# A change to a kernel

A Trainium2 kernel in raw Bass. Each change is traced through the code before it is run; then its result is given, and at the end why.

## The inputs

The reference program's inputs, by name, type and shape:

~~~text
x: float32 [32, 64, 256]
ctx_1024: float32 [32, 64, 128]
fside_BxSx2_0: float32 [32, 64, 2]
L0_xattn_Wq: float32 [256, 256]
L0_xattn_Wkv: float32 [128, 512]
L0_xattn_Wout: float32 [256, 256]
L0_xattn_bout: float32 [256]
L0_ffn_W1: float32 [1024, 256]
L0_ffn_b1: float32 [1024]
L0_ffn_W2: float32 [256, 1024]
L0_ffn_b2: float32 [256]
L0_ffn_s_act1: float32 [1]
L0_ffn_s_act2: float32 [1]
~~~

## The kernel

This version passes the check below. Parts that the changes do not touch are left out, as marked.

~~~python
import numpy as np
BATCH, SEQ, DIM, CTX = 32, 64, 256, 128
HEADS = 32
HD = DIM // HEADS
FFN = 1024
TOK = BATCH * SEQ
P = 128
TILES = TOK // P
GROUPS = 4
HG = HEADS // GROUPS
WIDE = 512
WT = WIDE // P
NWIDE = TOK // WIDE
CHUNK = 256
NCHUNK = TOK // CHUNK
KD = DIM // P
FT = FFN // P
HP = HEADS // 2
VC = HD + 1
AVN = 2 * 2 * VC
def _build(nc, t):
    import concourse.bass as bass
    from concourse import mybir
    f32, f16, bf16 = mybir.dt.float32, mybir.dt.float16, mybir.dt.bfloat16
    ALU = mybir.AluOpType
    ACT = mybir.ActivationFunctionType
    AX = mybir.AxisListType
    ReduceOp = bass.bass_isa.ReduceOp
    EPS = 1e-5
    ROUND = 1.5 * 2.0 ** 23
    SMIN, SMAX = -8.0, 7.0
    UMAX = 15.0
    QOFF = 128.0
    I32 = 2.0 ** 31
    FREQ = (1.0, float(np.float32(10000.0) ** np.float32(-0.5)))
    TWO_PI_HI = 6.28125
    TWO_PI_LO = float(2 * np.pi - 6.28125)
    PI_IN = 3.1415925
    SM_SCALE = float(1.0 / np.sqrt(HD).astype(np.float32))
    def sb(name, shape, dt=f32):
        return nc.alloc_sbuf_tensor(name, shape, dt)
    def sem(name):
        return nc.alloc_semaphore(name)
# ... lines 44 to 64 left out
    w1f = trig_or_ffn[:, 0:4 * WIDE]
    w2f = sb("w2f", [P, 4 * WIDE])
    w1q, w2q = (rot_or_w[:, i * 2 * WIDE:(i + 1) * 2 * WIDE].bitcast(bf16).rearrange("p (k n) -> p k n", k=k)
                for i, k in ((0, KD), (1, FT)))
    bout = sb("bout", [1, DIM])
    boutp = sb("boutp", [1, 3, DIM], bf16)
    bout_rows = sb("bout_rows", [3, DIM], bf16)
    b1 = sb("b1", [P, FT])
    b2 = sb("b2", [1, DIM])
# ... lines 74 to 101 left out
    nmax = sb("nmax", [P, 2, HEADS])
    mrow = sb("mrow", [HEADS, 2, P], f16)
    mgrp = sb("mgrp", [P, 2, HG, P], f16)
    ones = sb("ones", [P, SEQ], f16)
    p32 = ctx_or_p32[:, :].rearrange("p (g n) -> p g n", g=GROUPS)
# ... lines 107 to 110 left out
    on = trigT_or_o[:, 0:DIM].rearrange("p (s h d) -> p s h d", h=HP, s=2)
    oT = trigT_or_o[:, DIM:2 * DIM].rearrange("p (e s q) -> p e s q", s=2, e=2)
    rs = sb("rs", [P, TILES])
    rnd = sb("rnd", [P, 2])
    hq = [b.bitcast(bf16).rearrange("p (f t) -> p f t", f=FT) for b in (trig_or_ffn[:, 0:TOK], hl_or_h[:, :])]
    xq = trig_or_ffn[:, TOK:TOK + WT * DIM].rearrange("p (n d) -> p n d", n=WT)
# ... lines 117 to 122 left out
    sc = sb("sc", [P, 16])
    SW, ISW, C12, IC12, IS12, UA = (sc[:, 2 * i:2 * i + 2] for i in range(6))
    b1i = sb("b1i", [P, FT])
    b1u = sb("b1u", [P, FT])
# ... lines 127 to 132 left out
    qk_scr = nc.dram_tensor("qk_scr", [2 * GROUPS, HG, 16, TOK], f16).ap()
    ksw_scr = nc.dram_tensor("ksw_scr", [GROUPS, P, TOK], f16).ap()
    ps = nc.alloc_psum_tensor("ps", [P, 8, 512], f32)
    ld_ctx0, ld_wk, ld_wq = sem("ld_ctx0"), sem("ld_wk"), sem("ld_wq")
    ld_pos, ld_ctx, ld_x0, ld_x, ld_wv, ld_misc, ld_wf = (
        sem("ld_" + n) for n in ("pos", "ctx", "x0", "x", "wv", "misc", "wf"))
    ld_id = sem("ld_id")
    dch, dch2 = sem("dve_chain"), sem("pool_chain")
    bn_ok, ag_ok = sem("bn_ok"), sem("ag_ok")
    rs_ok, xqa_ok, xqb_ok = sem("rs_ok"), sem("xqa_ok"), sem("xqb_ok")
    trig_arg, trig_ok, trigT_ps, trigT_sb, tab_ps, tab_sb = (
        sem(n) for n in ("trig_arg", "trig_ok", "trigT_ps", "trigT_sb", "tab_ps", "tab_sb"))
    v_ps, vhi_ok, vlo_ok = sem("v_ps"), sem("vhi_ok"), sem("vlo_ok")
    consts_ok = sem("consts_ok")
    var_ok, rstd_ok, nmr_ok, xln_ok, xT_ps, xT_sb = (
        sem(n) for n in ("var_ok", "rstd_ok", "nmr_ok", "xln_ok", "xT_ps", "xT_sb"))
    proj_ps = [sem("q_ps"), sem("k_ps")]
    prod_half, rot_half = sem("prod_half"), sem("rot_half")
    hi_ok = [sem("qhi_ok"), sem("khi_ok")]
    lo_ok = [sem("qlo_ok"), sem("klo_ok")]
    scr_ok = [sem(f"scr{n}_ok") for n in range(NWIDE)]
    zeros_ok = sem("zeros_ok")
    ld_max = [sem("ld_max0"), sem("ld_max1")]
    ld_main = [sem("ld_main0"), sem("ld_main1")]
    s_ps, s_red = sem("s_ps"), sem("s_red")
    m_ps, m_sb, m_row = sem("m_ps"), sem("m_sb"), sem("m_row")
    st_ps, exp_ok, phi_ok, plo_ok = sem("st_ps"), sem("exp_ok"), sem("phi_ok"), sem("plo_ok")
    vm_ok = sem("vm_ok")
    av_ps, on_ok, rd_ok = sem("av_ps"), sem("on_ok"), sem("rd_ok")
    ot_ps, ot_sb = sem("ot_ps"), sem("ot_sb")
    wo_ps, x1_ok = sem("wo_ps"), sem("x1_ok")
    bout_ok, ld_bout, ld_rows = sem("bout_ok"), sem("ld_bout"), sem("ld_rows")
    wm_ok, wma_ok, isw_ok, wr_ok, wu_ok, wq_ok, bu_ok = (
        sem(n) for n in ("wm_ok", "wma_ok", "isw_ok", "wr_ok", "wu_ok", "wq_ok", "bu_ok"))
    ld_w2, st_ok = sem("ld_w2"), sem("st_ok")
    r2_ps, r2_read, r2_ok, r2_ld = sem("r2_ps"), sem("r2_read"), sem("r2_ok"), sem("r2_ld")
    var2_ok, rstd2_ok, xq_ok, xqT_ps, xqT_sb = (
        sem(n) for n in ("var2_ok", "rstd2_ok", "xq_ok", "xqT_ps", "xqT_sb"))
    h_ps, h_sb, h_ok, y_ps, y_ok = (sem(n) for n in ("h_ps", "h_sb", "h_ok", "y_ps", "y_ok"))
    out_ok = [sem("out0_ok"), sem("out1_ok")]
    x_tiles = t["x"].rearrange("(n p) d -> p n d", p=P)
    out_tiles = t["out"].rearrange("(n p) d -> p n d", p=P)
    ds = bass.ds
    LD_MISC = 16 * 5
    STORES = 16 * 4
    MAX_LOADS, MAIN_LOADS = 16 * (HG + 1), 16 * (HG + 2)
    TAIL = TILES // 4
    ZERO_PARTS = 4
    TABLE_BANKS = (0, 1, 2, 3)
    PARTS2 = ((0, TILES - WT), (TILES - WT, TILES))
    def lagged(it, j, lag):
        if j >= lag:
            return None if isinstance(it, int) and it == TAIL else (it, j - lag)
        return None if isinstance(it, int) and it == 0 else (it - 1, j - lag + 4)
    with nc.Block() as block:
        @block.sync
        def _(sp):
# ... lines 190 to 195 left out
            sp.dma_start(ctxT[:, WIDE:TOK], t["ctxT"][:, WIDE:TOK]).then_inc(ld_ctx, 16)
            sp.dma_start(w2f.rearrange("p (k n) -> p k n", k=FT),
                         t["w2"].rearrange("(k p) n -> p k n", p=P)).then_inc(ld_w2, 16)
            sp.dma_start(bout[:, :], t["bout"].rearrange("(a n) -> a n", a=1)).then_inc(ld_bout, 16)
# ... lines 200 to 205 left out
            def store_scratch(n):
                tok = slice(n * WIDE, (n + 1) * WIDE)
                for w in (1, 0):
                    sp.wait_ge(hi_ok[w], n + 1)
                    sp.wait_ge(lo_ok[w], n + 1)
                    sp.dma_start(qk_scr[w * GROUPS:(w + 1) * GROUPS].rearrange("g h (i x) t -> (g h i) x t", x=4)[:, :, tok],
                                 hl[n][w].rearrange("p e a t -> p (e a) t")).then_inc(scr_ok[n], 16)
                    if w:
                        for a in range(2):
                            sp.dma_start(ksw_scr.rearrange("g (r e a) t -> (g r) e a t", e=2, a=2)[:, :, 1 - a, tok],
                                         hl[n][1][:, :, a, :]).then_inc(scr_ok[n], 16)
            q_scr, k_scr = qk_scr[0:GROUPS], qk_scr[GROUPS:]
            def load_max_operands(tok0, b):
                tk = ds(tok0, CHUNK)
                for h in range(HG):
                    sp.dma_start(qk[16 * h:16 * h + 16, b, GROUPS:, h, :],
                                 k_scr[:, h].rearrange("g r t -> r g t")[:, :, tk]).then_inc(ld_max[b], 16)
                sp.dma_start(qst[:, b, :, :], q_scr.rearrange("g h r t -> (h r) g t")[:, :, tk]
                             ).then_inc(ld_max[b], 16)
            def load_main_operands(tok0, b):
                tk = ds(tok0, CHUNK)
                for h in range(HG):
                    sp.dma_start(qk[16 * h:16 * h + 16, b, 0:GROUPS, h, :],
                                 q_scr[:, h].rearrange("g r t -> r g t")[:, :, tk]).then_inc(ld_main[b], 16)
                sp.dma_start(kst[:, b, :, :], k_scr.rearrange("g h r t -> (h r) g t")[:, :, tk]
                             ).then_inc(ld_main[b], 16)
                sp.dma_start(ksw[:, b, :, :], ksw_scr.rearrange("g r t -> r g t")[:, :, tk]
                             ).then_inc(ld_main[b], 16)
            store_scratch(0)
            store_scratch(1)
            sp.wait_ge(scr_ok[0], STORES)
            sp.wait_ge(zeros_ok, 3)
            load_max_operands(0, 0)
            sp.wait_ge(scr_ok[1], STORES)
            load_main_operands(0, 0)
            store_scratch(2)
            sp.wait_ge(prod_half, 4 * NWIDE)
            sp.dma_start(w1f.rearrange("p (k n) -> p k n", k=KD),
                         t["w1"].rearrange("(k p) n -> p k n", p=P)).then_inc(ld_wf, 16)
            store_scratch(3)
            sp.wait_ge(bout_ok, 3)
            for i in range(3):
                sp.dma_start(bout_rows[i:i + 1, :], boutp[0:1, i, :]).then_inc(ld_rows, 16)
            def max_row(it, j):
                sp.wait_ge(m_sb, 4 * it + j + 1)
                sp.dma_start(mgrp[0:P:32, j % 2, :, :], mrow[:, j % 2, :]).then_inc(m_row, 16)
            def loads(it, last):
                max_row(it, 0)
                if isinstance(it, int) and it == 0:
                    sp.wait_ge(zeros_ok, 3 + ZERO_PARTS)
                    load_max_operands(CHUNK, 1)
                load_main_operands(it * 4 * P + CHUNK, 1)
                max_row(it, 1)
                if not last:
                    load_max_operands(it * 4 * P + 2 * CHUNK, 0)
                max_row(it, 2)
                if not last:
                    load_main_operands(it * 4 * P + 2 * CHUNK, 0)
                max_row(it, 3)
                if not last:
                    load_max_operands(it * 4 * P + 3 * CHUNK, 1)
            loads(0, False)
            sp.wait_ge(scr_ok[2], STORES)
            sp.wait_ge(scr_ok[3], STORES)
            with sp.Fori(1, NCHUNK // 2 - 1) as it:
                loads(it, False)
            loads(NCHUNK // 2 - 1, True)
            sp.wait_ge(r2_ok, 3)
            for i in range(3):
                sp.dma_start(r2rows[i:i + 1, :], r2p[0:1, i, :]).then_inc(r2_ld, 16)
            for n in range(NWIDE):
                for b in range(2):
                    sp.wait_ge(y_ok, 2 * n + b + 1)
                    tl = n * WT + 2 * b
                    sp.dma_start(out_tiles[:, tl:tl + 2, :], outt[:, n % 2, 2 * b:2 * b + 2, :]
                                 ).then_inc(out_ok[n % 2], 16)
            for o in out_ok:
                sp.wait_ge(o, 16 * NWIDE)
        @block.gpsimd
        def _(pool):
            pool.memset(mhalf[:, :], -0.5).then_inc(consts_ok, 1)
            pool.memset(neg128[:, :], -QOFF).then_inc(consts_ok, 1)
            pool.memset(ones3[:, :], 1.0).then_inc(consts_ok, 1)
            pool.memset(rnd[:, 0:1], ROUND).then_inc(consts_ok, 1)
            pool.memset(rnd[:, 1:2], -ROUND).then_inc(consts_ok, 1)
            pool.memset(ones[:, :], 1.0).then_inc(zeros_ok, 1)
            pool.memset(qk[:, 0, 0:GROUPS, :, :].bitcast(f32), 0.0).then_inc(zeros_ok, 1)
            def rstd1(part, first, last):
                pool.wait_ge(var_ok, part + 1)
                nc.gpsimd.tensor_tensor(rstd[:, first:last], ve[:, first:last], mhalf[:, first:last],
                                        ALU.pow).then_inc(rstd_ok, 1)
            def max_of_weights(i, count):
                pool.wait_ge(wm_ok, count)
                pool.wait_ge(rstd_ok, 2)
                nc.gpsimd.partition_all_reduce(wmaxa[:, i:i + 1], wmax[:, i:i + 1], P, ReduceOp.absmax
                                               ).then_inc(wma_ok, 1)
                pool.wait_ge(wma_ok, count)
            def clear_part(i):
                size = 2 * GROUPS // ZERO_PARTS
                pool.memset(qk[:, 1, i * size:(i + 1) * size, :, :].bitcast(f32), 0.0).then_inc(zeros_ok, 1)
            def rotate(n):
                for o, w in enumerate((1, 0)):
                    for h, op in enumerate((ALU.subtract, ALU.add)):
                        pool.wait_ge(prod_half, 4 * n + 2 * o + h + 1)
                        nc.gpsimd.tensor_tensor(rot[w][:, h * WIDE:(h + 1) * WIDE], prod[:, 2 * h, :],
                                                prod[:, 2 * h + 1, :], op).then_inc(rot_half, 1)
                if n < 2:
                    clear_part(ZERO_PARTS - 2 + n)
                if n == NWIDE - 1:
                    pool.wait_ge(xT_ps, KD * NWIDE)
                    pool.memset(xln_or_v[:, :], 0.0).then_inc(dch2, 1)
                pool.wait_ge(hi_ok[0], n + 1)
                nc.gpsimd.tensor_tensor(hl[n][0][:, :, 1, :], rot[0].rearrange("p (e t) -> p e t", e=2),
                                        hl[n][0][:, :, 0, :], ALU.subtract).then_inc(lo_ok[0], 1)
            pool.wait_ge(consts_ok, 5)
            rstd1(0, 0, WT)
            pool.memset(qk[:, 0, GROUPS:, :, :].bitcast(f32), 0.0).then_inc(zeros_ok, 1)
            for i in range(ZERO_PARTS - 2):
                clear_part(i)
            rstd1(1, WT, TILES)
            for n in range(NWIDE):
                rotate(n)
            pool.wait_ge(dch2, 1)
            pool.wait_ge(lo_ok[0], NWIDE)
            for b in range(2):
                v = vmov[64 * b:64 * b + 64, :, 0, :].rearrange("p u (h s e c) -> p u h s e c", s=2, e=2, c=VC)
                for u in range(2):
                    pool.memset(v[:, u, :, b, :, HD], 1.0).then_inc(dch2, 1)
            pool.wait_ge(dch2, 5)
            max_of_weights(1, 1)
            def low_part(it, ph):
                for g in range(GROUPS):
                    pool.wait_ge(phi_ok, GROUPS * (4 * it + ph) + g + 1)
                    cols = slice(512 * g, 512 * g + 512)
                    nc.gpsimd.tensor_tensor(p_lo[:, ph % 2, cols], p32[:, g, :], p_hi[:, ph % 2, cols],
                                            ALU.subtract).then_inc(plo_ok, 1)
            low_part(0, 0)
            low_part(0, 1)
            pool.wait_ge(plo_ok, 2 * GROUPS)
            max_of_weights(0, 2)
            low_part(0, 2)
            with pool.Fori(1, TAIL) as it:
                for j in range(4):
                    low_part(*lagged(it, j, 1))
            def rstd2(part):
                first, last = PARTS2[part]
                pool.wait_ge(var2_ok, part + 1)
                nc.gpsimd.tensor_tensor(rstd[:, first:last], ve[:, first:last], mhalf[:, first:last],
                                        ALU.pow).then_inc(rstd2_ok, 1)
            rstd2(0)
            low_part(TAIL - 1, 3)
            rstd2(1)
        @block.scalar
        def _(act):
            act.dma_start(ident[:, :], t["ident"]).then_inc(ld_id, 16)
# ... lines 361 to 364 left out
            nc.scalar.activation(trig[:, :], y8[:, :], ACT.Sin).then_inc(trig_ok, 1)
            def v_high(r):
                act.wait_ge(v_ps, r + 1)
                nc.scalar.activation(v_hi[:, r * WT:(r + 1) * WT, :].rearrange("p n d -> p (n d)"),
                                     ps[:, 6:8, :].rearrange("p b n -> p (b n)"), ACT.Copy).then_inc(vhi_ok, 1)
            def xT_copy(n):
                for k in range(KD):
                    act.wait_ge(xT_ps, KD * n + k + 1)
                    nc.scalar.activation(xT[:, k, ds(n * WIDE, WIDE)], ps[:, k, :], ACT.Copy).then_inc(xT_sb, 1)
            def norm1(n):
                if isinstance(n, int) and n < 2:
                    act.wait_ge(nmr_ok, n + 1)
                if not (isinstance(n, int) and n == 0):
                    act.wait_ge(xT_ps, KD * n)
                for i in range(WT):
                    ins = nc.scalar.activation(
                        xln[:, i, :], x_sb[:, ds(n * WT + i, 1), :].rearrange("p o d -> p (o d)"), ACT.Identity,
                        scale=rstd[:, ds(n * WT + i, 1)], bias=nmr[:, ds(n * WT + i, 1)])
                ins.then_inc(xln_ok, 1)
            def high_part(n, w):
                act.wait_ge(rot_half, 4 * n + 4 - 2 * w)
                if n == NWIDE - 1:
                    act.wait_ge(scr_ok[0], STORES)
                nc.scalar.activation(hl[n][w][:, :, 0, :], rot[w].rearrange("p (e t) -> p e t", e=2),
                                     ACT.Copy).then_inc(hi_ok[w], 1)
            norm1(0)
            xT_copy(0)
            act.wait_ge(trigT_ps, 1)
            nc.scalar.activation(trigT[:, :], ps[0:24, 2:4, :].bitcast(bf16).rearrange("p b n -> p (b n)"),
                                 ACT.Copy).then_inc(trigT_sb, 1)
            for i in range(8):
                act.wait_ge(tab_ps, i + 1)
                nc.scalar.activation(cs[:, i // 4, (i % 4) * WIDE:(i % 4 + 1) * WIDE],
                                     ps[:, TABLE_BANKS[i % 4], :], ACT.Copy).then_inc(tab_sb, 1)
            norm1(1)
            v_high(0)
            for n in range(NWIDE):
                high_part(n, 1)
                if n + 1 < NWIDE:
                    xT_copy(n + 1)
                high_part(n, 0)
                if n + 1 < NWIDE:
                    v_high(n + 1)
                if n + 2 < NWIDE:
                    norm1(n + 2)
            def weight_round():
                act.wait_ge(isw_ok, 1)
                nc.scalar.activation(w2f[:, :], w2f[:, :], ACT.Identity, scale=ISW[:, 1:2], bias=rnd[:, 0:1]
                                     ).then_inc(wr_ok, 1)
                act.wait_ge(wr_ok, 1)
                for w in range(2):
                    act.wait_ge(lo_ok[w], NWIDE)
                nc.scalar.activation(w2q.rearrange("p k n -> p (k n)"), w2f[:, :], ACT.Identity,
                                     bias=rnd[:, 1:2]).then_inc(wu_ok, 1)
            def exps(it, ph, gs):
                p = 4 * it + ph
                for g in gs:
                    act.wait_ge(st_ps, GROUPS * p + g + 1)
                    if not (isinstance(it, int) and p < 1):
                        act.wait_ge(plo_ok, GROUPS * (p - 1) + g + 1)
                    nc.scalar.activation(p32[:, g, :], ps[:, 2 + g % 2, :], ACT.Exp, scale=SM_SCALE
                                         ).then_inc(exp_ok, 1)
            def high_probs(it, ph, gs):
                p = 4 * it + ph
                for g in gs:
                    act.wait_ge(exp_ok, GROUPS * p + g + 1)
                    if isinstance(it, int) and p == 0 and g == 0:
                        act.wait_ge(scr_ok[2], STORES)
                    if not (isinstance(it, int) and p < 2) and g == 0:
                        act.wait_ge(av_ps, 2 * (p - 1))
                    nc.scalar.activation(p_hi[:, ph % 2, 512 * g:512 * g + 512], p32[:, g, :], ACT.Copy
                                         ).then_inc(phi_ok, 1)
            def v_copy(it, j):
                if isinstance(it, int) and 4 * it + j < 1:
                    act.wait_ge(dch2, 5)
                    act.wait_ge(vlo_ok, NWIDE)
                if not (isinstance(it, int) and 4 * it + j < 2):
                    act.wait_ge(av_ps, 2 * (4 * it + j - 1))
                for b in range(2):
                    for part, v in ((0, v_hi), (1, v_lo)):
                        dst = vmov[64 * b:64 * b + 64, j % 2, part, :].rearrange(
                            "p (h s e c) -> p h s e c", s=2, e=2, c=VC)[:, :, b, :, 0:HD]
                        src = v[64 * b:64 * b + 64, ds(it * 4 + j, 1), :].rearrange(
                            "p o (h e c) -> p (o h) e c", e=2, c=HD)
                        last = nc.scalar.activation(dst, src, ACT.Copy)
                last.then_inc(vm_ok, 1)
            def max_copy(it, ph):
                p = 4 * it + ph
                act.wait_ge(m_ps, p + 1)
                if not (isinstance(it, int) and p < 2):
                    act.wait_ge(m_row, 16 * (p - 1))
                nc.scalar.activation(mrow[:, ph % 2, :], ps[0:HEADS, 6, 256:384], ACT.Copy).then_inc(m_sb, 1)
            def oT_copy(it, ph):
                p = 4 * it + ph
                act.wait_ge(ot_ps, p + 1)
                if not (isinstance(it, int) and p < 1):
                    act.wait_ge(wo_ps, p)
                nc.scalar.activation(oT.rearrange("p e s q -> p s e q"),
                                     ps[:, 6, 0:256].rearrange("p (s e q) -> p s e q", s=2, e=2),
                                     ACT.Copy).then_inc(ot_sb, 1)
            def step(it, j):
                l, m, tail = lagged(it, j, 1), lagged(it, j, 3), isinstance(it, int) and it == TAIL
                if l:
                    v_copy(*l)
                if l:
                    exps(*l, (0, 1,))
                if l:
                    high_probs(*l, (0,))
                if m:
                    oT_copy(*m)
                if l:
                    high_probs(*l, (1,))
                if l:
                    exps(*l, (2,))
                if not tail:
                    max_copy(it, j)
                if l:
                    high_probs(*l, (2,))
                if l:
                    exps(*l, (3,))
                if l:
                    high_probs(*l, (3,))
                if isinstance(it, int) and it == 0:
                    if j == 0:
                        weight_round()
            for j in range(4):
                step(0, j)
            with act.Fori(1, TAIL) as it:
                for j in range(4):
                    step(it, j)
            def xqT_copy(n):
                act.wait_ge(xqT_ps, n + 1)
                if n > 1:
                    act.wait_ge(h_ps, FT * (n - 1))
                nc.scalar.activation(xqT[n % 2][:, :, :].rearrange("p k t -> p (k t)"), ps[:, 0, :].bitcast(bf16),
                                     ACT.Copy).then_inc(xqT_sb, 1)
            def hidden(n):
                for f in range(FT):
                    act.wait_ge(h_ps, FT * n + f + 1)
                    if f == 0 and n > 1:
                        act.wait_ge(y_ps, 2 * (n - 1))
                    nc.scalar.activation(hq[n % 2][:, f, :], ps[:, 1 + f % 4, :], ACT.Identity, scale=UA[:, 0:1],
                                         bias=b1u[:, f:f + 1]).then_inc(h_sb, 1)
                    if f == 5 and n and n + 1 < NWIDE:
                        xqT_copy(n + 1)
# ... lines 510 to 519 left out
        def _(dve):
            V = nc.vector
            chain = [0]
            def link(ins):
                chain[0] += 1
                ins.then_inc(dch, 1)
                dve.wait_ge(dch, chain[0])
# ... lines 527 to 539 left out
            def row_stats(tile):
                V.bn_stats(bnst[:, ds(tile, 1), :].rearrange("p o s -> p (o s)"),
                           x_sb[:, ds(tile, 1), :].rearrange("p o d -> p (o d)")).then_inc(bn_ok, 1)
            def variance(part, first, last, rows, done):
                dve.wait_ge(bn_ok, rows)
                b, m, v = bnst[:, first:last, :], mv[:, first:last, :], ve[:, first:last]
                V.tensor_tensor(m[:, :, 1], b[:, :, 1], b[:, :, 4], ALU.subtract)
                V.tensor_tensor(m[:, :, 0], b[:, :, 1], b[:, :, 4], ALU.add)
# ... lines 548 to 556 left out
            def three_parts(row, parts, done):
                for i in range(3):
                    V.tensor_copy(parts[:, i, :], row).then_inc(done, 1)
                    dve.wait_ge(done, i + 1)
                    if i < 2:
                        link(V.tensor_tensor(row, row, parts[:, i, :], ALU.subtract))
            def mean_over_deviation(part, first, last):
                dve.wait_ge(rstd_ok, part + 1)
                V.scalar_tensor_tensor(out=nmr[:, first:last], in0=mv[:, first:last, 0], scalar=-1.0,
                                       in1=rstd[:, first:last], op0=ALU.mult, op1=ALU.mult).then_inc(nmr_ok, 1)
            def v_low(r):
                dve.wait_ge(vhi_ok, r + 1)
                V.tensor_tensor(v_lo[:, r * WT:(r + 1) * WT, :].rearrange("p n d -> p (n d)"),
                                ps[:, 6:8, :].rearrange("p b n -> p (b n)"),
                                v_hi[:, r * WT:(r + 1) * WT, :].rearrange("p n d -> p (n d)"),
                                ALU.subtract).then_inc(vlo_ok, 1)
            def k_low(n):
                dve.wait_ge(hi_ok[1], n + 1)
                V.tensor_tensor(hl[n][1][:, :, 1, :], rot[1].rearrange("p (e t) -> p e t", e=2),
                                hl[n][1][:, :, 0, :], ALU.subtract).then_inc(lo_ok[1], 1)
            def weight_max(i):
                dve.wait_ge((ld_wf, ld_w2)[i], 16)
                V.tensor_reduce(wmax[:, i:i + 1], (w1f, w2f[:, :])[i], AX.X, ALU.max,
                                apply_absolute_value=True).then_inc(wm_ok, 1)
            def weight_scale(i):
                dve.wait_ge(wma_ok, 2 - i)
                link(V.tensor_scalar(SW[:, i:i + 1], wmaxa[:, i:i + 1], 1.0 / SMAX, None, ALU.mult))
                V.reciprocal(ISW[:, i:i + 1], SW[:, i:i + 1]).then_inc(isw_ok, 1)
            def biases():
                dve.wait_ge(ld_misc, LD_MISC)
# ... lines 587 to 597 left out
            def weight_round():
                link(V.tensor_scalar(w1f, w1f, ISW[:, 0:1], ROUND, ALU.mult, ALU.add))
                V.tensor_scalar(w1q.rearrange("p k n -> p (k n)"), w1f, ROUND, SMIN, ALU.subtract, ALU.max
                                ).then_inc(wu_ok, 1)
            def weight_clip(i):
                dve.wait_ge(wu_ok, 2 - i)
                q = (w1q, w2q)[i].rearrange("p k n -> p (k n)")
                V.tensor_scalar(q, q, SMIN, SMAX, ALU.max, ALU.min).then_inc(wq_ok, 1)
            def products(n, w):
                o = 1 - w
                if True:
                    dve.wait_ge(proj_ps[w], n + 1)
                    for h in range(2):
                        if not (isinstance(n, int) and n == 0 and o == 0):
                            dve.wait_ge(rot_half, 4 * n + 2 * o + h - 1)
                        for eo, trg in ((0, h), (1, 1 - h)):
                            ins = V.tensor_tensor(prod[:, 2 * h + eo, :], ps[:, 2 + 2 * w + eo, :],
                                                  cs[:, trg, ds(n * WIDE, WIDE)], ALU.mult)
                        ins.then_inc(prod_half, 1)
            dve.wait_ge(ld_x0, 16)
            for i in range(WT):
                row_stats(i)
            variance(0, 0, WT, WT, var_ok)
            tr = trig[:, :].rearrange("p (n j) -> p n j", j=8)
            dve.wait_ge(trig_ok, 1)
            link(V.tensor_copy(trig3[:, :, 0:8], tr))
            link(V.tensor_tensor(tr, tr, trig3[:, :, 0:8], ALU.subtract))
            link(V.tensor_copy(trig3[:, :, 8:16], tr))
            link(V.tensor_tensor(tr, tr, trig3[:, :, 8:16], ALU.subtract))
            V.tensor_copy(trig3[:, :, 16:24], tr).then_inc(trig_ok, 1)
            mean_over_deviation(0, 0, WT)
            dve.wait_ge(ld_id, 32)
            V.tensor_copy(sel16[:, :], sel[:, :]).then_inc(consts_ok, 1)
            V.tensor_copy(ident16[:, :], ident[:, :]).then_inc(consts_ok, 1)
            dve.wait_ge(ld_x, 16)
            with dve.Fori(1, NWIDE) as n:
                for i in range(WT):
                    row_stats(n * WT + i)
            variance(1, WT, TILES, TILES, var_ok)
            dve.wait_ge(tab_sb, 8)
            for n in range(NWIDE):
                products(n, 1)
                if n == 0:
                    mean_over_deviation(1, WT, TILES)
                v_low(n)
                if n == 2:
                    dve.wait_ge(ld_bout, 16)
                    three_parts(bout[:, :], boutp, bout_ok)
                if n == 3:
                    weight_max(1)
                products(n, 0)
                k_low(n)
            def reduces(it, ph, gs):
                p = 4 * it + ph
                for g in gs:
                    dve.wait_ge(s_ps, GROUPS * p + g + 1)
                    V.tensor_reduce(nmax[:, ph % 2, HG * g:HG * g + HG],
                                    ps[:, g % 2, :].rearrange("p (h k) -> p h k", k=SEQ), AX.X, ALU.max,
                                    negate=True).then_inc(s_red, 1)
            def normalise(it, ph):
                p = 4 * it + ph
                dve.wait_ge(av_ps, 2 * (p + 1))
                for e in range(2):
                    av = ps[64 * e:64 * e + 64, 4:6, 0:HP // 2 * AVN].rearrange(
                        "p b (h e c) -> p b h e c", e=2, c=VC)[:, :, :, e, :]
                    V.reciprocal(rden[64 * e:64 * e + 64, :].rearrange("p (b h) -> p b h", b=2),
                                 av[:, :, :, HD]).then_inc(rd_ok, 1)
                dve.wait_ge(rd_ok, 2 * (p + 1))
                if not (isinstance(it, int) and p < 1):
                    dve.wait_ge(ot_ps, p)
                for e in range(2):
                    for q in range(2):
                        av = ps[64 * e:64 * e + 64, 4:6, 0:HP // 2 * AVN].rearrange(
                            "p b (h s e c) -> p b h s e c", s=2, e=2, c=VC)[:, :, :, q, e, :]
                        rd = rden[64 * e:64 * e + 64, :].rearrange("p (b h s) -> p b h s", b=2, s=2)[:, :, :, q]
                        ins = V.tensor_tensor(
                            on[64 * e:64 * e + 64, q, :, :].rearrange("p (b h) d -> p b h d", b=2),
                            av[:, :, :, 0:HD], rd.unsqueeze(3).to_broadcast([64, 2, HP // 2, HD]), ALU.mult)
                ins.then_inc(on_ok, 1)
            def residual(it, ph):
                p = 4 * it + ph
                dve.wait_ge(wo_ps, p + 1)
                xt = x_sb[:, ds(p, 1), :].rearrange("p o d -> p (o d)")
                V.tensor_tensor(xt, ps[:, 7, 0:DIM], xt, ALU.add).then_inc(x1_ok, 1)
            def step(it, j):
                tail = isinstance(it, int) and it == TAIL
                if (m := lagged(it, j, 3)):
                    normalise(*m)
                if tail and j == 1:
                    norm2_factors(0)
                    norm2(0)
                if not tail:
                    reduces(it, j, (0, 1))
                if (l := lagged(it, j, 4)):
                    residual(*l)
                if not tail:
                    reduces(it, j, (2, 3))
                if isinstance(it, int) and it == 0:
                    if j == 0:
                        weight_scale(1)
                    if j == 1:
                        weight_max(0)
                    if j == 2:
                        weight_clip(1)
                    if j == 3:
                        weight_scale(0)
                        biases()
                if (m := lagged(it, j, 4)):
                    dve.wait_ge(x1_ok, 4 * m[0] + m[1] + 1)
                    row_stats(4 * m[0] + m[1])
                if isinstance(it, int) and it == TAIL:
                    after_tail_step(j)
            def norm2_factors(part):
                first, last = PARTS2[part]
                dve.wait_ge(rstd2_ok, part + 1)
                V.tensor_scalar(rs[:, first:last], rstd[:, first:last], IS12[:, 0:1], None, ALU.mult).then_inc(rs_ok, 1)
            def norm2(n):
                dve.wait_ge(rs_ok, 1 if n < NWIDE - 1 else 2)
                for i in range(WT):
                    tl = n * WT + i
                    ins = V.tensor_scalar(xq[:, i, :], x_sb[:, tl, :], mv[:, tl, 0:1], rs[:, tl:tl + 1],
                                          ALU.subtract, ALU.mult)
                ins.then_inc(xqa_ok, 1)
                if n:
                    dve.wait_ge(xqT_ps, n)
# ... lines 723 to 726 left out
            def clip_hidden(n, fs):
                for f in fs:
                    dve.wait_ge(h_sb, FT * n + f + 2)
                    h = hq[n % 2][:, f:f + 2, :]
                    V.tensor_scalar(h, h, QOFF, QOFF + UMAX, ALU.max, ALU.min).then_inc(h_ok, 1)
            def finish(n, b):
                dve.wait_ge(y_ps, 2 * n + b + 1)
                if b == 0 and n > 1:
                    dve.wait_ge(out_ok[n % 2], 32 * (n // 2))
                V.scalar_tensor_tensor(
                    out=outt[:, n % 2, 2 * b:2 * b + 2, :].rearrange("p n d -> p (n d)"),
                    in0=ps[:, 5 + b, :], scalar=C12[:, 1:2],
                    in1=x_sb[:, n * WT + 2 * b:n * WT + 2 * b + 2, :].rearrange("p n d -> p (n d)"),
                    op0=ALU.mult, op1=ALU.add).then_inc(y_ok, 1)
            def constant_row():
                dve.wait_ge(r2_ps, 1)
                V.tensor_tensor(r2[:, :], ps[0:1, 1, 0:DIM], b2i[:, :], ALU.add).then_inc(r2_read, 1)
# ... lines 744 to 775 left out
        def _(pe):
            T = nc.tensor
            def v_round(r):
                if r:
                    pe.wait_ge(vhi_ok, r)
                    pe.wait_ge(vlo_ok, r)
                for i in range(WT):
                    tl = r * WT + i
                    ins = T.matmul(ps[:, 6 + i // 2, (i % 2) * DIM:(i % 2 + 1) * DIM],
                                   ctxT[:, tl * P:(tl + 1) * P], wv[:, :], start=True, stop=True)
                ins.then_inc(v_ps, 1)
            def x_transposes(n):
                pe.wait_ge(xln_ok, n + 1)
                if not (isinstance(n, int) and n == 0):
                    pe.wait_ge(xT_sb, KD * n)
                for k in range(KD):
                    for i in range(WT):
                        ins = T.transpose(ps[:, k, i * P:(i + 1) * P], xln[:, i, k * P:(k + 1) * P], ident[:, :])
                    ins.then_inc(xT_ps, 1)
            def project_k(n):
                if n:
                    pe.wait_ge(prod_half, 4 * n - 2)
                for eo in range(2):
                    ins = T.matmul(ps[:, 4 + eo, :], wk[:, eo * P:(eo + 1) * P],
                                   ctxT[:, n * WIDE:(n + 1) * WIDE], start=True, stop=True)
                ins.then_inc(proj_ps[1], 1)
            def project_q(n):
                if n:
                    pe.wait_ge(prod_half, 4 * n)
                pe.wait_ge(xT_sb, KD * (n + 1))
                for eo in range(2):
                    for k in range(KD):
                        ins = T.matmul(ps[:, 2 + eo, :], wq[:, k, eo * P:(eo + 1) * P],
                                       xT[:, k, n * WIDE:(n + 1) * WIDE], start=(k == 0), stop=(k == KD - 1))
                ins.then_inc(proj_ps[0], 1)
# ... lines 811 to 833 left out
            for n in range(1, NWIDE):
# ... lines 835 to 837 left out
                project_q(n)
            def max_logits(it, ph, gs):
                p, b = 4 * it + ph, ph // 2
                if gs[0] == 0:
                    pe.wait_ge(ld_max[b], MAX_LOADS * (it + 1))
                for g in gs:
                    if not (isinstance(it, int) and GROUPS * p + g < 2):
                        pe.wait_ge(s_red, GROUPS * p + g - 1)
                    for s in range(2):
                        c = (ph % 2) * P + s * SEQ
                        ins = T.matmul(ps[64 * s:64 * s + 64, g % 2, :], qst[:, b, g, c:c + SEQ],
                                       qk[:, b, GROUPS + g, :, c:c + SEQ], start=True, stop=True)
                    ins.then_inc(s_ps, 1)
            def logits(it, ph, gs):
                p, b = 4 * it + ph, ph // 2
                if gs[0] == 0:
                    pe.wait_ge(ld_main[b], MAIN_LOADS * (it + 1))
                for g in gs:
                    if not (isinstance(it, int) and GROUPS * p + g < 2):
                        pe.wait_ge(exp_ok, GROUPS * p + g - 1)
                    for st, mo in ((kst, qk), (ksw, qk)):
                        for s in range(2):
                            c = (ph % 2) * P + s * SEQ
                            T.matmul(ps[64 * s:64 * s + 64, 2 + g % 2, :], st[:, b, g, c:c + SEQ],
                                     mo[:, b, g, :, c:c + SEQ], start=(st is kst), stop=False)
                if gs[0] == 0:
                    pe.wait_ge(m_row, 16 * (p + 1))
                for g in gs:
                    R = slice(32 * g, 32 * g + 1)
                    for s in range(2):
                        ins = T.matmul(ps[64 * s:64 * s + 64, 2 + g % 2, :], ones[R, :],
                                       mgrp[R, ph % 2, :, s * SEQ:s * SEQ + SEQ], start=False, stop=True)
                    ins.then_inc(st_ps, 1)
            def max_transpose(it, ph):
                p = 4 * it + ph
                pe.wait_ge(s_red, GROUPS * (p + 1))
                if not (isinstance(it, int) and p < 3):
                    pe.wait_ge(ot_sb, p - 2)
                T.transpose(ps[0:HEADS, 6, 256:384], nmax[:, ph % 2, :], ident[:, :]).then_inc(m_ps, 1)
            def attend(it, ph, half):
                p = 4 * it + ph
                if half == 0:
                    pe.wait_ge(vm_ok, p + 1)
                    if not (isinstance(it, int) and p < 1):
                        pe.wait_ge(on_ok, p)
                pe.wait_ge(plo_ok, GROUPS * p + 2 * half + 2)
                for hp in range(HP // 2 * half, HP // 2 * (half + 1)):
                    out = ps[:, 4 + hp // 8, (hp % 8) * AVN:(hp % 8 + 1) * AVN]
                    for i, (pr, part) in enumerate(((p_hi, 0), (p_hi, 1), (p_lo, 0))):
                        ins = T.matmul(out, pr[:, ph % 2, hp * P:(hp + 1) * P],
                                       vmov[:, ph % 2, part, hp * AVN:(hp + 1) * AVN],
                                       start=(i == 0), stop=(i == 2))
                    if hp % 8 == 7:
                        ins.then_inc(av_ps, 1)
            def o_transposes(it, ph, copied):
                p = 4 * it + ph
                pe.wait_ge(on_ok, p + 1)
                pe.wait_ge(m_sb, copied)
                if not (isinstance(it, int) and p < 1):
                    pe.wait_ge(ot_sb, p)
                for s in range(2):
                    ins = T.transpose(ps[:, 6, s * P:(s + 1) * P], on[:, s, :, :].rearrange("p h d -> p (h d)"), ident[:, :])
                ins.then_inc(ot_ps, 1)
            def out_project(it, ph):
                p = 4 * it + ph
                pe.wait_ge(ot_sb, p + 1)
                if isinstance(it, int) and p == 0:
                    pe.wait_ge(ld_misc, LD_MISC)
                    pe.wait_ge(ld_rows, 48)
                if not (isinstance(it, int) and p < 1):
                    pe.wait_ge(x1_ok, p)
                for e in range(2):
                    T.matmul(ps[:, 7, 0:DIM], oT[:, e, :, :].rearrange("p s q -> p (s q)"), wo[:, e, :],
                             start=(e == 0), stop=False)
                ins = T.matmul(ps[:, 7, 0:DIM], ones3[:, :], bout_rows[:, :], start=False, stop=True)
                ins.then_inc(wo_ps, 1)
            def step(it, j):
                tail = isinstance(it, int) and it == TAIL
                l, a, o, w = (lagged(it, j, lag) for lag in (1, 2, 3, 4))
                if not tail:
                    max_logits(it, j, (0, 1,))
                if w:
                    out_project(*w)
                if a:
                    attend(*a, 0)
                if not tail:
                    max_logits(it, j, (2, 3,))
                if l:
                    logits(*l, (0, 1,))
                if o:
                    o_transposes(*o, TILES if tail else 4 * it + j)
                if a:
                    attend(*a, 1)
                if l:
                    logits(*l, (2,))
                if l:
                    logits(*l, (3,))
                if not tail:
                    max_transpose(it, j)
            for j in range(4):
                step(0, j)
            with pe.Fori(1, TAIL) as it:
                for j in range(4):
                    step(it, j)
            def constant_row():
                pe.wait_ge(wq_ok, 1)
                for f in range(FT):
                    ins = T.matmul(ps[0:1, 1, 0:DIM], neg128[:, :], w2q[:, f, :], start=(f == 0), stop=(f == FT - 1))
                ins.then_inc(r2_ps, 1)
            def xq_transposes(n):
                pe.wait_ge(xq_ok, n + 1)
                if n:
                    pe.wait_ge(xqT_sb, n)
                for k in range(KD):
                    for i in range(WT):
                        c = k * WIDE + i * P
                        ins = T.transpose(ps[:, 0, :].bitcast(bf16)[:, c:c + P], xq16[:, i, k * P:(k + 1) * P],
                                          ident16[:, :])
                ins.then_inc(xqT_ps, 1)
            def ffn1(n, f):
                if f == 0:
                    pe.wait_ge(xqT_sb, n + 1)
                if n or f > 3:
                    pe.wait_ge(h_sb, FT * n + f - 3)
                for k in range(KD):
                    ins = T.matmul(ps[:, 1 + f % 4, :], w1q[:, k, f * P:(f + 1) * P], xqT[n % 2][:, k, :],
                                   start=(k == 0), stop=(k == KD - 1))
                ins.then_inc(h_ps, 1)
# ... lines 966 to 999 left out
def kernel(**inputs):
# ... lines 1001 to 1030 left out
    for name, v in lay.items():
        v = np.ascontiguousarray(v)
        arrays[f"in_{name}"] = v
        t[name] = nc.dram_tensor(f"in_{name}", v.shape, _mybir.dt.from_np(v.dtype), kind="ExternalInput").ap()
    t["out"] = nc.dram_tensor("out_y", (TOK, DIM), _mybir.dt.float32, kind="ExternalOutput").ap()
# ... lines 1036 to 1039 left out
~~~

## The check

Each version is built for the chip and then run in the instruction-level simulator with its race detector on. The run must end, and the outputs must be finite and agree with the reference within bounds. A version can fail by a data race, a semaphore race, a deadlock, NaN or inf, wrong values, a read of memory that it has not written, or a refusal by the build. The simulator fills memory that was never written with NaN and refuses most reads of bytes that still belong to an earlier tile. The race detector takes semaphore waits and drains, with what follows from them, as order. Queue order serves between TensorE's matmuls and transposes, except in the row-tile case below; on another engine it does not order a compute instruction's write after an earlier compute instruction's read, whatever the distance. It also counts as data races, when nothing orders them, two engines on one PSUM bank and 32-partition quadrant, reads included; two matmuls from different row tiles of one tiling mode into one bank and quadrant; and two Pool instructions in which different Q7 cores both read or both write the same 16 partitions, the cores being counted from each operand's start partition. A wait on an engine's compute instruction covers its earlier compute instructions. Most reads of SBUF or PSUM bytes last written under another tensor's name are refused, padding included.

## Change 1, to the kernel above

~~~diff
--- before.py
+++ after.py
@@ -243,19 +243,23 @@
             sp.dma_start(w1f.rearrange("p (k n) -> p k n", k=KD),
                          t["w1"].rearrange("(k p) n -> p k n", p=P)).then_inc(ld_wf, 16)
             store_scratch(3)
-            sp.wait_ge(bout_ok, 3)
-            for i in range(3):
-                sp.dma_start(bout_rows[i:i + 1, :], boutp[0:1, i, :]).then_inc(ld_rows, 16)
             def max_row(it, j):
                 sp.wait_ge(m_sb, 4 * it + j + 1)
                 sp.dma_start(mgrp[0:P:32, j % 2, :, :], mrow[:, j % 2, :]).then_inc(m_row, 16)
             def loads(it, last):
+                first = isinstance(it, int) and it == 0
                 max_row(it, 0)
-                if isinstance(it, int) and it == 0:
+                if first:
                     sp.wait_ge(zeros_ok, 3 + ZERO_PARTS)
                     load_max_operands(CHUNK, 1)
+                    max_row(0, 1)
                 load_main_operands(it * 4 * P + CHUNK, 1)
-                max_row(it, 1)
+                if first:
+                    sp.wait_ge(bout_ok, 3)
+                    for i in range(3):
+                        sp.dma_start(bout_rows[i:i + 1, :], boutp[0:1, i, :]).then_inc(ld_rows, 16)
+                else:
+                    max_row(it, 1)
                 if not last:
                     load_max_operands(it * 4 * P + 2 * CHUNK, 0)
                 max_row(it, 2)
@@ -325,6 +329,8 @@
             rstd1(1, WT, TILES)
             for n in range(NWIDE):
                 rotate(n)
+                if n == 1:
+                    max_of_weights(1, 1)
             pool.wait_ge(dch2, 1)
             pool.wait_ge(lo_ok[0], NWIDE)
             for b in range(2):
@@ -332,7 +338,6 @@
                 for u in range(2):
                     pool.memset(v[:, u, :, b, :, HD], 1.0).then_inc(dch2, 1)
             pool.wait_ge(dch2, 5)
-            max_of_weights(1, 1)
             def low_part(it, ph):
                 for g in range(GROUPS):
                     pool.wait_ge(phi_ok, GROUPS * (4 * it + ph) + g + 1)
@@ -396,8 +401,8 @@
                 act.wait_ge(tab_ps, i + 1)
                 nc.scalar.activation(cs[:, i // 4, (i % 4) * WIDE:(i % 4 + 1) * WIDE],
                                      ps[:, TABLE_BANKS[i % 4], :], ACT.Copy).then_inc(tab_sb, 1)
+            v_high(0)
             norm1(1)
-            v_high(0)
             for n in range(NWIDE):
                 high_part(n, 1)
                 if n + 1 < NWIDE:
@@ -407,10 +412,10 @@
                     v_high(n + 1)
                 if n + 2 < NWIDE:
                     norm1(n + 2)
+            act.wait_ge(isw_ok, 1)
+            nc.scalar.activation(w2f[:, :], w2f[:, :], ACT.Identity, scale=ISW[:, 1:2], bias=rnd[:, 0:1]
+                                 ).then_inc(wr_ok, 1)
             def weight_round():
-                act.wait_ge(isw_ok, 1)
-                nc.scalar.activation(w2f[:, :], w2f[:, :], ACT.Identity, scale=ISW[:, 1:2], bias=rnd[:, 0:1]
-                                     ).then_inc(wr_ok, 1)
                 act.wait_ge(wr_ok, 1)
                 for w in range(2):
                     act.wait_ge(lo_ok[w], NWIDE)
@@ -464,10 +469,13 @@
                                      ACT.Copy).then_inc(ot_sb, 1)
             def step(it, j):
                 l, m, tail = lagged(it, j, 1), lagged(it, j, 3), isinstance(it, int) and it == TAIL
+                early = isinstance(it, int) and (it, j) == (0, 1)
+                if early:
+                    max_copy(it, j)
                 if l:
                     v_copy(*l)
                 if l:
-                    exps(*l, (0, 1,))
+                    exps(*l, (0, 1))
                 if l:
                     high_probs(*l, (0,))
                 if m:
@@ -476,7 +484,7 @@
                     high_probs(*l, (1,))
                 if l:
                     exps(*l, (2,))
-                if not tail:
+                if not (tail or early):
                     max_copy(it, j)
                 if l:
                     high_probs(*l, (2,))
@@ -640,13 +648,15 @@
                 if n == 0:
                     mean_over_deviation(1, WT, TILES)
                 v_low(n)
-                if n == 2:
+                if n == 1:
+                    weight_max(1)
+                if n == 3:
                     dve.wait_ge(ld_bout, 16)
                     three_parts(bout[:, :], boutp, bout_ok)
-                if n == 3:
-                    weight_max(1)
                 products(n, 0)
                 k_low(n)
+                if n == 2:
+                    weight_scale(1)
             def reduces(it, ph, gs):
                 p = 4 * it + ph
                 for g in gs:
@@ -693,8 +703,6 @@
                 if not tail:
                     reduces(it, j, (2, 3))
                 if isinstance(it, int) and it == 0:
-                    if j == 0:
-                        weight_scale(1)
                     if j == 1:
                         weight_max(0)
                     if j == 2:
@@ -913,26 +921,29 @@
                 ins.then_inc(wo_ps, 1)
             def step(it, j):
                 tail = isinstance(it, int) and it == TAIL
+                early = isinstance(it, int) and (it, j) == (0, 1)
                 l, a, o, w = (lagged(it, j, lag) for lag in (1, 2, 3, 4))
                 if not tail:
-                    max_logits(it, j, (0, 1,))
+                    max_logits(it, j, (0, 1))
                 if w:
                     out_project(*w)
                 if a:
                     attend(*a, 0)
                 if not tail:
-                    max_logits(it, j, (2, 3,))
+                    max_logits(it, j, (2, 3))
+                if early:
+                    pe.wait_ge(m_sb, 1)
+                    max_transpose(it, j)
                 if l:
-                    logits(*l, (0, 1,))
+                    logits(*l, (0, 1))
                 if o:
                     o_transposes(*o, TILES if tail else 4 * it + j)
                 if a:
                     attend(*a, 1)
                 if l:
                     logits(*l, (2,))
-                if l:
                     logits(*l, (3,))
-                if not tail:
+                if not (tail or early):
                     max_transpose(it, j)
             for j in range(4):
                 step(0, j)
~~~

### Trace

1. Hunks in order.
 - SP: the `bout_ok` wait and `bout_rows` DMAs (`ld_rows`) move into `loads(0, ...)`. On the first trip `max_row(0, 1)` moves ahead of `load_main_operands(CHUNK, 1)`; it touches `m_sb`, `mgrp[.., 1]`, `m_row`.
 - Pool: `max_of_weights(1, 1)` moves after `rotate(1)` (`wm_ok`, `wma_ok`, `wmaxa`).
 - ScalarE: `v_high(0)` goes before `norm1(1)`. The `w2f` scaling (`isw_ok`, `wr_ok`) moves out of `weight_round`. `max_copy(0, 1)` goes to the front of step (0,1) (bank 6, `mrow`, `m_sb`).
 - DVE: `weight_max(1)` goes to n=1, `three_parts` to n=3, `weight_scale(1)` to the end of n=2.
 - PE: in step (0,1) `max_transpose(0, 1)` moves before `logits(0, 0)`, behind a new `pe.wait_ge(m_sb, 1)`. The two single-group `logits` calls share one `if l`.

2. `bout_rows`. Does any reader starve? DVE increments `bout_ok` three times at n=3, before the attention loop. SP waits for 3 after `max_row(0, 1)`, which itself needs DVE's `reduces(0, 1)`, later on that queue. The reader is `out_project(0, 0)` in PE step (1,0). The DMAs need nothing from that step. No cycle appears.

3. Pool and the w2 scale. DVE at n=1 runs `weight_max(1)` after `ld_w2` 16, giving `wm_ok` = 1. It then runs `products(1, 0)`, which takes `prod_half` to 8. Pool finishes `rotate(1)` and meets `wm_ok` 1; `rstd_ok` 2 is its own earlier work, fed by `var_ok`. The all-reduce gives `wma_ok` = 1. DVE after `k_low(2)` needs `wma_ok` >= 2 - 1 = 1, met without `rotate(2)`. Its `link` keeps counting `dch` in program order.

4. Could the all-reduce clash with its new Pool neighbours? Before it stands the `lo_ok[0]` subtraction of `rotate(1)`, formerly drained at this place by `lo_ok` and `dch2` waits. Both instructions have operands from partition 0 over 128 partitions, so core k serves 16k..16k+15 in each operand, and `wmax`/`wmaxa` are separate tensors. After it, `pool.wait_ge(wma_ok, count)` holds `rotate(2)` back. The partition-64 memsets come later and keep their `dch2` 5 wait.

5. `w2f` on ScalarE. `isw_ok` >= 1 follows `weight_scale(1)`, which follows the all-reduce, which follows `wm_ok`; so DVE's read of `w2f` and the DMA into it are complete. `rnd` is covered through Pool's `consts_ok` 5 wait ahead of that chain. The second increment of `isw_ok` comes from the same engine at step (0,3), so 1 is unambiguous. The `w2q` write, which overlays `rot`, stays behind `wr_ok` and both `lo_ok` waits.

6. `v_high(0)` before `norm1(1)`. It waits `v_ps` 1 from `v_round(0)`. If PE placed `x_transposes(1)` ahead of `v_round(0)`, ScalarE would hang, since `xln_ok` 2 comes from `norm1(1)`. PE lines 811 to 833 and 835 to 837 are left out. The printed lines show no such order, and `n = 1` starts at line 834. This stays open and carries no verdict.

7. `max_transpose(0, 1)`, bank 6. Its former predecessor `logits(0, 0)` waited `m_row` 16, which implied that `max_copy(0, 0)` had read bank 6. The new `m_sb` 1 wait replaces that implication. `s_red` 8 comes from DVE `reduces(0, 1)`, which needs only `s_ps` 8. Those max logits use `ld_max[0]` (ph 1, b = 0), loaded before the loop. ScalarE step (0,1) starts with `max_copy(0, 1)` on `m_ps` 2, reachable without `exps`. No deadlock, and no bank conflict here.

8. `m_row`: which increments can meet which wait? In the old order:
 - SP issues row 0 after `m_sb` 1; PE `logits(0, 0)` waits `m_row` 16.
 - Only then does PE run `max_transpose(0, 1)`, ScalarE raise `m_sb` to 2, and SP issue row 1.
 So row 0 had fully landed before row 1 existed, and 16 could only mean row 0.

9. In the new order:
 - SP issues row 0 (`.then_inc(m_row, 16)`) after `m_sb` 1, waits `zeros_ok` 7, issues the five max loads, then waits `m_sb` 2.
 - PE passes `m_sb` 1 and `s_red` 8 and transposes, giving `m_ps` = 2.
 - ScalarE `max_copy(0, 1)` skips its `m_row` wait because p = 1 < 2, and raises `m_sb` to 2.
 - SP issues row 1, again adding 16 to `m_row`.
 Does anything on this path wait on `m_row`? `max_transpose(0, 1)` does not, `max_copy(0, 1)` does not, and SP does not. PE's `m_row` 16 wait in `logits(0, 0)` now stands after the transpose.

10. Can queue order on SP save it? The Trainium skill's DMA page says that completion is not FIFO per issuing engine, that each of up to 16 engines posts its own +1, and that two DMAs in flight on one semaphore can satisfy a wait before the first has landed. So `pe.wait_ge(m_row, 16 * (p + 1))` with p = 0 can be met by a mix of row 0 and row 1 increments. PE may then read `mgrp[R, 0, ...]` while row 0 is still arriving. The five loads between take issue time but no semaphore enforces completion.

11. Later trips. `logits(0, 1)` waits 32, and with rows 0 and 1 the only ones issued that means both. `max_transpose(0, 2)` follows it, so row 2 is issued only after 32. For it = 1 and beyond, `max_transpose(it, j)` again follows the `logits` of the preceding phase. The overlap is confined to the pair of rows 0 and 1.

12. Weighing. The riskiest unseen point, step 6, is unproven. The `m_row` overlap is structural: no wait separates the two producers, so a detector that reasons from waits finds it on any schedule. The same gap also leaves the row 0 write of `mgrp` unordered against the PE read, but its root is the ambiguous semaphore wait. The forecast is a semaphore race on `m_row` at the wait for 16.

Verdict before the run: it fails with a semaphore race (chance of passing: 6 in 100).

### Result

The version failed with a semaphore race.

~~~text
SemaphoreRace: PE (I-2055) waits for semaphore $155 m_row >= 16, which can be met by SP (I-123) (incremented it to 16) and also by SP (I-135) (incremented it to 32): on hardware the wait may pass after either.
~~~

## Trying a fix

Steps 8 to 10 found this fault: PE I-2055 is the `m_row` wait for 16, SP I-123 is row 0 (count 16) and I-135 is row 1 (count 32). A repair can order row 1 after row 0's landing. SP is the place, since both DMAs are issued there.

~~~diff
--- before.py
+++ after.py
@@ -253,4 +253,5 @@
                     sp.wait_ge(zeros_ok, 3 + ZERO_PARTS)
                     load_max_operands(CHUNK, 1)
+                    sp.wait_ge(m_row, 16)
                     max_row(0, 1)
                 load_main_operands(it * 4 * P + CHUNK, 1)
~~~

Row 1 is now issued only after row 0's 16 increments, so its own come after those that PE counted. The same order serves the wait for 16 in `max_copy(0, 2)`. Row 0 depends on nothing later, so no cycle forms, and rows 2 and 3 still follow PE's waits for 32 and 48. I-135 ran, so SP got past the moved Pool and ScalarE work. A second race in the moved code remains the chief risk. Chance of passing: 88 in 100.

The patched version passed the check.

The run confirms that the `m_row` race is gone; the patched version was not run on a chip. The patch cures the fault, and the early transpose and `max_copy(0, 1)` stay. It gives up the overlap of the transfers of rows 0 and 1, and holds the DMAs behind row 1 on SP's queue. A wait for `m_row` 16 on ScalarE before `max_copy(0, 1)` would also order them.

## Why change 1 failed

The Trainium skill's DMA page says that the engines of a DMA post their +1 separately, so two DMAs in flight on one semaphore can satisfy a wait early. An increment left out of a `wait_ge`'s count is safe if it is ordered after the wait or after the increments counted. Before the change, `logits(0, 0)` stood ahead of `max_transpose(0, 1)` on PE and gave that order. A chip could therefore read `mgrp` before row 0 is complete; not run.

The trace in hindsight. The forecast before the run was right. Steps 8 to 10 decided it. Step 11 recounts correctly: `logits(0, 1)` waits 32, the sum of both rows, before `max_transpose(0, 2)`.

Step 7's closing words "No deadlock, and no bank conflict here" fit the result, since the patched version keeps that order. Step 6 rested on left-out PE lines; the patched version keeps `v_high(0)` first, so that doubt is settled as far as the simulator goes. The wait for `ld_rows` 48 in `out_project` is guarded by `isinstance(it, int) and p == 0`, and inside `pe.Fori` `it` is likely not an int, so step 2's reader likely has no such wait; that `out_project(0, 0)` reads `bout_rows` in order after its DMAs rests on the run that passed. Step 12's side remark on row 0's write of `mgrp` has the same root, and the patched version passes with the rows ordered.

Steps 9 and 10 miscount the loads between the two rows: `HG` is 32 // 4 = 8, so `load_max_operands` issues nine DMAs (`MAX_LOADS` is 16 * 9), not five. The forecast does not rest on that number, since none of those loads is waited for between the rows.

To carry over. When a producer is moved ahead of the wait that used to separate two DMAs on one semaphore, check whether both can now be in flight; if so, that wait no longer identifies the first DMA.
